# A change to a kernel

A Trainium2 kernel in raw Bass for eight cores. Each change is traced through the code before it is run; then its result is given, and at the end why.

## The inputs

From the reference program:

~~~python
kernel_name = 'mk_seq_postln_d1_jaxref_1024_22cbdc'
def setup_inputs(seed: int = 0):
    np.random.seed(seed)
    _w = jnp.asarray
    def _L0_attn_setup():
        import jax, jax.numpy as jnp
        import numpy as np
        DIM = 1024
        NUM_HEADS = 16
        NUM_GROUPS = 8
        def grouped_linear(x, w, b):
            B, N, Cin = x.shape
            G = w.shape[0]
            xg = x.reshape(B, N, G, Cin // G)
            out = jnp.einsum('bngi,gio->bngo', xg, w)
            out = out.reshape(B, N, -1)
            if b is not None:
                out = out + b
            return out
        key = jax.random.key(seed)
        k1, k2, k3, k4 = jax.random.split(key, 4)
        G = NUM_GROUPS
        x = jax.random.normal(k1, (2, 2048, DIM), dtype=jnp.float32)
        w_qkv = jax.random.normal(k2, (G, DIM // G, 3 * DIM // G), dtype=jnp.float32) * (DIM // G) ** (-0.5)
        w_proj = jax.random.normal(k3, (G, DIM // G, DIM // G), dtype=jnp.float32) * (DIM // G) ** (-0.5)
        b_proj = jax.random.normal(k4, (DIM,), dtype=jnp.float32) * 0.02
        return {'x': x, 'w_qkv': w_qkv, 'w_proj': w_proj, 'b_proj': b_proj}
    _L0_attn_in = _L0_attn_setup()
    def _L0_ffn_setup():
        import jax, jax.numpy as jnp
        import numpy as np
        HIDDEN = 1024
        INNER = 4096
        def _weight_quant(w):
            scale = 1.0 / jnp.clip(jnp.mean(jnp.abs(w)), 1e-05)
            wq = jnp.clip(jnp.round(w * scale), -1.0, 1.0) / scale
            return w + jax.lax.stop_gradient(wq - w)
        def _act_quant(x):
            scale = 127.0 / jnp.clip(jnp.max(jnp.abs(x), axis=-1, keepdims=True), 1e-05)
            xq = jnp.clip(jnp.round(x * scale), -128.0, 127.0) / scale
            return x + jax.lax.stop_gradient(xq - x)
        def _bitlinear(x, w):
            return jnp.einsum('bsi,oi->bso', _act_quant(x), _weight_quant(w))
        key = jax.random.key(seed)
        k0, k1, k2, k3 = jax.random.split(key, 4)
        x = jax.random.normal(k0, (4, 2048, HIDDEN), dtype=jnp.float32)
        w_gate = jax.random.normal(k1, (INNER, HIDDEN), dtype=jnp.float32) / np.sqrt(HIDDEN)
        w_up = jax.random.normal(k2, (INNER, HIDDEN), dtype=jnp.float32) / np.sqrt(HIDDEN)
        w_down = jax.random.normal(k3, (HIDDEN, INNER), dtype=jnp.float32) / np.sqrt(INNER)
        return {'x': x, 'w_gate': w_gate, 'w_up': w_up, 'w_down': w_down}
    _L0_ffn_in = _L0_ffn_setup()
    _d = {
        "L0_attn_x": _L0_attn_in["x"],
        "L0_attn_w_qkv": _L0_attn_in["w_qkv"],
        "L0_attn_w_proj": _L0_attn_in["w_proj"],
        "L0_attn_b_proj": _L0_attn_in["b_proj"],
        "L0_ffn_w_gate": _L0_ffn_in["w_gate"],
        "L0_ffn_w_up": _L0_ffn_in["w_up"],
        "L0_ffn_w_down": _L0_ffn_in["w_down"],
    }
    _x0 = _d["L0_attn_x"]
    _d["L0_attn_x"] = jax.random.normal(jax.random.fold_in(jax.random.key(seed), 1), (8, 2048, 1024), dtype=_x0.dtype)
    del _x0
    return _d
~~~

## The kernel

This version passes the check below. Parts that the changes do not touch are left out, as marked.

~~~python
import contextlib
from collections import deque
import numpy as np
import concourse.bass as bass
import concourse.mybir as mybir
from concourse.bass_utils import run_bass_kernel_spmd
F32 = mybir.dt.float32
BF16 = mybir.dt.bfloat16
FP16 = mybir.dt.float16
FP8 = mybir.dt.float8e4
I32 = mybir.dt.int32
I8 = mybir.dt.int8
# ... lines 13 to 17 left out
RND = 1536.0
BASE = 16512
LIMIT = 229344
NSTEP = 512
FIRST_SUM = 14
HALF = NSTEP // 2
PIECES = ((2, 0), (0, 0), (5, 0), (2, 1), (5, 1), (2, 2), (5, 2), (2, 3), (5, 3), (0, 1), (0, 2), (0, 3))
# ... lines 25 to 30 stand in the diff
    return P, qc, kc
class Schedule:
    def __init__(self):
        self.units = []
        self.place = {}
        self.counts = {}
        self.bank_user = {}
        self.slot_user = {}
        self.unit = 0
        self.now = 0
        self.step = 0
        self.later = []
# ... lines 43 to 45 left out
        self.bg = deque()
        self.bg_credit = 0.0
        self.pend = deque()
        self.d_done = 0
        self.pair_i = 0
        self.pairs = [(6, 7)]
        self.loaded = 0
        self.done_loads = set()
        self.slot_load = {}
        self.hold = True
# ... lines 56 to 61 stand in the diff
        self.slots_at_t0 = None
        self.slots_at_d0 = None
        self.make()
    def put(self, *unit):
        self.units.append(unit)
    def count(self, what, key, by=1):
        n = self.counts.get(what, 0)
        self.place[(what, key)] = n
        self.counts[what] = n + by
    def n(self, what, key):
        return self.place[(what, key)] + 1
    def take_bank(self, b, key):
        before = self.bank_user.get(b)
        self.bank_user[b] = key
        return 0 if before is None else self.n("evac", before)
    def weight_order(self):
        order = []
        xgroups = {0: 3, 8: 6, 16: 1, 26: 4, 36: 7}
        sums = [("sum", 1, k) for k in range(32)] + [("sum", 0, k) for k in range(22, 32)]
        ns = 0
        for n, (_, w, k) in enumerate(sums):
# ... lines 83 to 177 left out
        w, k, b, what = self.second.popleft()
# ... lines 179 to 183 left out
    def total(self, w, b):
        key = ("wtot", w)
        free = self.take_bank(b, key)
# ... lines 187 to 199 left out
        while (w, k) not in self.tern:
# ... lines 201 to 207 left out
    def run_later(self, force=False):
        again = True
        while again:
            again = False
            for n, (when, what, x) in enumerate(self.later):
                if force or when <= self.now:
                    self.later.pop(n)
                    if what == "mult":
                        self.count("mult", x)
                        self.put("mult", x)
                    elif self.gu_on:
                        self.totals.append(x)
                    else:
                        self.unit += 1
                        self.total(x, 6 + (self.unit - 1) % 2)
                    again = True
                    break
    def qkv(self, p, what, j):
        key = (p, what, j)
        b = 6 + self.unit % 2
        self.unit += 1
        free = self.take_bank(b, key)
# ... lines 230 to 241 left out
    def att_steps(self):
        i = self.step
        if i >= NSTEP:
            return
        for k in range(2):
            if i + 2 + k < NSTEP:
                self.put("st", i + 2 + k)
        if i >= HALF:
            self.count("pv", i)
            self.place[("pv", i + 1)] = self.place[("pv", i)]
            self.put("pv2", i)
            if i % 16 == 14:
                self.norm(i // 16)
        for k in range(2):
            self.now += 1
            if i < HALF:
                self.count("pv", i + k)
                self.put("pv1", i + k)
                if (i + k) % 16 == 15:
                    self.norm(i // 16)
            self.step += 1
            self.run_later()
            P, qc, kc = step_of(i + k)
            if qc == 0 and kc == 4 and 8 <= P + 1 < 16:
                self.put("pair", P + 1)
# ... lines 267 to 274 left out
    def bgstep(self, us):
        left = us + self.bg_credit
        while self.bg and left > 0:
            cost, *unit = self.bg.popleft()
            left -= cost
            kind, t = unit[0], unit[1]
            if kind == "ln0" or kind == "ln1":
                self.count("lnA", (kind, t), 1 if kind == "ln0" else LN_STATS + 1)
            elif kind == "x0":
                self.count("lnA", (kind, t))
            elif kind == "x1":
                self.count("lnA", (kind, t), 6)
            elif kind == "x2":
                self.count("lnA", (kind, t), 2)
            elif kind == "yn0" or kind == "yn1":
                self.count("lnB", (kind, t), 1 if kind == "yn0" else LN_STATS + 1)
            elif kind == "yn2":
                self.count("lnB", (kind, t))
            elif kind == "hmax":
# ... lines 294 to 303 stand in the diff
    def turn(self):
        while self.pend and self.pend[0][0] < self.d_done + 2:
            t, c = self.pend.popleft()
            self.put("hT", t, c)
            self.hT.add((t, c))
    def proj(self, t, hf):
        key = ("proj", t, hf)
        free = self.take_bank(6 + hf, key)
        self.count("proj", (t, hf))
# ... lines 313 to 316 left out
    def gu(self, t, oc, tick):
# ... lines 318 to 321 left out
        for w, b in ((0, gb), (1, ub)):
            key = ("gu", t, oc, w)
            free = self.take_bank(b, key)
            self.put("gu0", t, oc, w, b, free)
            tick(0.62)
            self.count("gu", (t, oc, w))
            self.count("evac", key)
            self.put("gu1", t, oc, w, b)
            if w == 1:
                self.bg.append((0.7, "hmax", t, oc))
# ... lines 332 to 339 stand in the diff
        self.put("sd", t)
        self.count("sd", t)
        for hf in range(2):
            key = ("down", t, hf)
            free = self.take_bank(pr[hf], key)
            for g in range(8):
                if g == 7:
                    self.count("down", (t, hf))
                    self.count("evac", key)
                self.put("down", t, hf, g, pr[hf], free)
                tick(1.1)
# ... lines 351 to 356 stand in the diff
        self.last_limit = [None] * 4
        self.last_abs = 32
        self.wgen = self.weight_units()
        for n, (g, j) in enumerate(PIECES):
            if n < 2:
                self.count("xcast_v", (g, j))
# ... lines 363 to 378 left out
        for i in range(0, 268, 2):
            P = i // 32
# ... lines 381 to 411 left out
        assert not todo
        while self.bg:
            self.bgstep(1.0)
# ... lines 415 to 428 stand in the diff
            acc[0] += rate
# ... lines 430 to 435 stand in the diff
            if not self.wdone:
                self.credit = min(self.credit + 0.8, 2.0)
                if self.credit > 0:
# ... lines 439 to 455 stand in the diff
                if t + 1 < 16:
                    self.put("xb", t + 1)
                    if t + 2 < 16 and (t + 2) // 8 == t // 8:
                        self.put("at", t + 2)
            elif kind == "GU":
                for oc in range(8):
                    self.need_weights(1, 8 * (oc // 2) + 7)
# ... lines 463 to 468 stand in the diff
                        self.need_weights(2, k)
                    self.slots_at_d0 = dict(self.slot_user)
                self.put("xp", t)
            else:
                while (t, 3) not in self.hT:
                    self.bgstep(1.0)
                self.down(t, tick)
        while self.bg:
# ... lines 477 to 480 left out
    def lacks(self, sem, n):
        if n <= self.value.get(sem.name, 0):
            return False
        self.value[sem.name] = n
        return True
class Signals:
    def __init__(self, ctx, nc):
        def one(name):
            return ctx.enter_context(nc.semaphore(name))
        def some(name, n):
# ... lines 491 to 503 stand in the diff
        self.kl, self.vl, self.ql = some("kl", 2), some("vl", 2), some("ql", 2)
        self.at = some("at", 2)
        self.xb, self.atl, self.xps, self.xqT = some("xb", 2), some("atl", 2), some("xps", 2), some("xqT", 2)
        self.hqT = [some(f"hqT{b}_", 4) for b in range(2)]
        self.y2l, self.yst = some("y2l", 2), some("yst", 2)
def build():
    nc = bass.Bass("TRN2", target_bir_lowering=False)
    ctx = contextlib.ExitStack()
    xT_d = nc.dram_tensor("xT", [8, 128, 2048], F32, kind="ExternalInput")
# ... lines 513 to 516 left out
    w_d = [nc.dram_tensor(n, [32, 128, 1024], F32, kind="ExternalInput")
# ... lines 518 to 524 left out
    off = [BASE]
    def alloc(name, shape, dtype, at=None):
        nbytes = mybir.dt.size(dtype)
        for d in shape[1:]:
            nbytes *= d
        nbytes = (nbytes + 31) // 32 * 32
        if at is None:
            at = off[0]
            off[0] = at + nbytes
        assert at + nbytes <= LIMIT, f"SBUF overflow: {name} {at + nbytes}"
        return nc.alloc_sbuf_tensor_at(name, list(shape), dtype, offset=at), at
    W_sb, W_o = [], []
    for n in ("wgq", "wuq", "wdq"):
        t_, wo = alloc(n, [128, 32, 1024], FP8)
# ... lines 539 to 547 stand in the diff
    AT = [alloc(f"AT{i}", [128, 7, 128], BF16)[0] for i in range(2)]
    blo, _ = alloc("blo", [128, 1024], BF16, at=off[0] - 3584)
    b3, _ = alloc("b3", [128, 1024], BF16)
    onesb, _ = alloc("onesb", [128, 128], BF16)
    wproj_sb, _ = alloc("wproj_sb", [128, 1024], BF16)
    XB = [alloc(f"XB{i}", [128, 1024], F32)[0] for i in range(2)]
    XQ, XQo = alloc("XQ", [128, 1024], BF16)
    XQh, _ = alloc("XQh", [128, 1024], FP16, at=XQo)
    G1 = [alloc(f"G1{i}", [128, 1024], I8)[0] for i in range(4)]
    xqT = []
    for i in range(2):
        t_, o_ = alloc(f"xqT{i}", [128, 8, 128], BF16)
        xqT.append(t_)
        if i == 0:
            QS, _ = alloc("QS", [128, 2, 1024], BF16, at=o_)
# ... lines 563 to 568 left out
    bmid, _ = alloc("bmid", [128, 1024], BF16, at=XQo)
    h_sb, hh_sb, h_o = [], [], []
# ... lines 571 to 575 left out
    wqkv_sb, _ = alloc("wqkv_sb", [128, 3072], BF16, at=h_o[0])
    hqT, hqT_o = [], []
    for i in range(2):
        t_, o_ = alloc(f"hqT{i}", [128, 32, 128], BF16)
        hqT.append(t_)
        hqT_o.append(o_)
    Y2, Y2_o = [], []
    for i in range(2):
# ... lines 584 to 589 stand in the diff
    RC = alloc("RC", [128, 16], F32)[0]
    RS = alloc("RS", [128, 16], F32)[0]
    ones, _ = alloc("ones", [128, 128], F32)
    asum, _ = alloc("asum", [128, 96], F32)
    wst, _ = alloc("wst", [128, 24], F32)
    lnA, _ = alloc("lnA", [128, 32], F32)
    lnB, _ = alloc("lnB", [128, 32], F32)
    tsc, _ = alloc("tsc", [128, 16], F32)
    csc, _ = alloc("csc", [128, 16], F32)
    sdc, _ = alloc("sdc", [128, 16], F32)
    hm, _ = alloc("hm", [128, 32], F32)
# ... lines 601 to 607 left out
    ps = ctx.enter_context(nc.psum_tensor("ps", [128, 4096], F32))
    def bank(i, n=1):
        return ps[:, 512 * i: 512 * (i + n)]
    S = Signals(ctx, nc)
# ... lines 612 to 617 left out
    def of_tile(t):
        return 16 * (t // 2 + 1)
    def stored(p):
        return 16 * (p // 2 + 1)
    def rows_stored(P):
        return 16 * (P + 1 - P // 8)
# ... lines 624 to 627 left out
    with nc.Block() as block:
        @block.sync
        def _(e):
# ... lines 631 to 635 left out
            def slot_free(user):
                if user is None:
                    return
                what, key = user
# ... lines 640 to 654 left out
                if what == "wmul_a" and w.lacks(S.wmul_a, v):
                    e.wait_ge(S.wmul_a, v)
                if what == "qkv" and w.lacks(S.qkv, v):
                    e.wait_ge(S.qkv, v)
            for kind, *a in units:
                if kind == "wload":
# ... lines 661 to 663 left out
                    src = xT_d[wi][:, 1024 * k:1024 * k + 1024] if o[0] == "x" else w_d[wi][k]
                    e.dma_start(stage[s][:, :], src).then_inc(S.stg[s], 16)
                elif kind == "xb":
                    t, = a
                    if t >= 2:
                        e.wait_ge(S.lnA, n("lnA", ("x2", t - 2)))
                        e.wait_ge(S.xps[t % 2], of_tile(t - 2))
# ... lines 671 to 681 left out
                        e.wait_ge(S.qst[0], stored(6))
                        e.wait_ge(S.qst[1], stored(7))
                    e.dma_start_transpose(xqT[t % 2][:, :, :], XQ[:, :]).then_inc(S.xqT[t % 2], 16)
                elif kind == "hT":
# ... lines 686 to 692 stand in the diff
                        for s in ((6, 7), (2, 3))[b]:
                            slot_free(plan.slots_at_t0[s])
                    e.dma_start_transpose(hqT[b][:, 8 * c:8 * c + 8, :],
                                          h_sb[b][:, 1024 * c:1024 * c + 1024]).then_inc(S.hqT[b][c], 16)
                elif kind == "xp":
                    t, = a
                    b = t % 2
                    e.wait_ge(S.xps[b], of_tile(t))
                    if t < 2:
                        slot_free(plan.slots_at_d0[t])
                    else:
                        e.wait_ge(S.yst[b], of_tile(t - 2))
                    e.dma_start(Y2[b][:, :], xp_s[128 * t:128 * t + 128, :]).then_inc(S.y2l[b], 16)
                elif kind == "yn2":
                    t, = a
                    e.wait_ge(S.lnB, n("lnB", ("yn2", t)))
                    e.dma_start(y_d[128 * t:128 * t + 128, :], Y2[t % 2][:, :]).then_inc(S.yst[t % 2], 16)
            for b in range(2):
                e.wait_ge(S.yst[b], of_tile(14))
        @block.scalar
        def _(e):
# ... lines 714 to 716 left out
            for i, co in enumerate((1024, 0, 2048)):
                e.copy(wqkv_sb[:, co:co + 256], stage[6][:, 256 * i:256 * i + 256])._wait_ge(
                    S.w0[i], 16).then_inc(S.wcopy, 1)
            blocks = 0
            for kind, *a in units:
                if kind == "st":
                    i, = a
                    e.activation(P_sb[i % 4][:, :], bank(2 * (i % 2), 2), AF.Exp, bias=-C0,
                                 scale=0.125)._wait_ge(S.st, i + 1).then_inc(S.exp, 1)
                elif kind == "wsum" and a[0][1] == 2:
                    o, = a
                    _, _, k, s, _ = o
                    if w.lacks(S.tern, n("tern", (1, 31))):
                        e.wait_ge(S.tern, n("tern", (1, 31)))
# ... lines 731 to 735 left out
                elif kind == "wmul" and a[0][1] == 2:
                    o, b, _, limited, _ = a
                    _, wi, k, s, loaded = o
                    if limited is not None and w.lacks(S.tern, n("tern", limited)):
                        e.wait_ge(S.tern, n("tern", limited))
                    if w.lacks(S.wstat, 5):
                        e.wait_ge(S.wstat, 5)
                    i = e.activation(G1[b][:, :], stage[s][:, :], AF.Identity, bias=0.0, scale=wst[:, 18:19])
# ... lines 744 to 749 stand in the diff
                    blocks += 1
                    if w.lacks(S.lnA, n("lnA", ("x1", t)) + 3):
                        e.wait_ge(S.lnA, n("lnA", ("x1", t)) + 3)
                    if blocks > 2:
                        before = divmod(8 * t + oc - 2, 8)
                        e.wait_ge(S.evac, n("evac", ("gu", *before, 1)))
                    e.activation(T_sb[j][:, :], bank(b), AF.Tanh, bias=0.0, scale=tsc[:, t:t + 1])._wait_ge(
                        S.gu, n("gu", (t, oc, 0))).then_inc(S.tanh, 1)
        @block.vector
        def _(e):
# ... lines 760 to 764 left out
            def rsqrt(ln, var, out, s, v):
                x, y, a = ln[:, var:var + 1], ln[:, out:out + 1], ln[:, out + 1:out + 2]
                xi, yi, ai = x.bitcast(I32), y.bitcast(I32), a.bitcast(I32)
                e.tensor_scalar(x, x, EPS, None, ALU.add)._wait_ge(s, v).then_inc(s, 1)
                e.tensor_scalar(ai, xi, 1, None, ALU.arith_shift_right)._wait_ge(s, v + 1).then_inc(s, 1)
                e.tensor_scalar(yi, ai, -1, 0x5F3759DF, ALU.mult, ALU.add)._wait_ge(s, v + 2).then_inc(s, 1)
                for r in range(3):
                    u = v + 3 + 3 * r
                    e.tensor_scalar(a, y, y, x, ALU.mult, ALU.mult)._wait_ge(s, u).then_inc(s, 1)
                    e.tensor_scalar(a, a, -0.5, 1.5, ALU.mult, ALU.add)._wait_ge(s, u + 1).then_inc(s, 1)
                    e.tensor_scalar(y, y, a, None, ALU.mult)._wait_ge(s, u + 2).then_inc(s, 1)
            blocks = 0
            for kind, *a in units:
                if kind == "qkv":
                    p, what, j, b, _ = a
                    buf = p % 2
                    if what == "v":
                        if p >= 2:
                            if w.lacks(S.pv, n("pv", 32 * (p - 2) + 31)):
                                e.wait_ge(S.pv, n("pv", 32 * (p - 2) + 31))
# ... lines 785 to 802 left out
                    e.tensor_copy(dst, bank(b))._wait_ge(S.qkv, n("qkv", (p, what, j))).then_inc(S.evac, 1)
                elif kind == "bias":
                    e.memset(b3[:, :], 0.0).then_inc(S.bias, 1)
                    e.wait_ge(S.bias0, 16)
                    e.tensor_copy(b3[0:1, :], bf[0:1, :])._wait_ge(S.bias, 1).then_inc(S.bias, 1)
                    e.tensor_tensor(bf[0:1, :], bf[0:1, :], b3[0:1, :], ALU.subtract)._wait_ge(
                        S.bias, 2).then_inc(S.bias, 1)
                    e.tensor_copy(bmid[0:1, :], bf[0:1, :])._wait_ge(S.bias, 3).then_inc(S.bias, 1)
# ... lines 811 to 905 left out
                elif kind == "proj":
                    t, hf, _ = a
                    b = t % 2
                    sl = slice(512 * hf, 512 * hf + 512)
# ... lines 910 to 946 left out
                elif kind == "x2":
                    t, = a
                    v = n("lnA", ("x2", t))
                    if t >= 1:
                        e.wait_ge(S.xqT[(t - 1) % 2], of_tile(t - 1))
                    e.tensor_scalar(XQh[:, :], XB[t % 2][:, :], lnA[:, 19:20], RND, ALU.mult, ALU.add)._wait_ge(
                        S.lnA, n("lnA", ("x1", t)) + 5).then_inc(S.lnA, 1)
                    e.tensor_scalar(XQ[:, :], XQh[:, :], -RND, None, ALU.add)._wait_ge(S.lnA, v).then_inc(S.lnA, 1)
                elif kind == "gu1":
                    t, oc, wi, b = a
                    T = T_sb[blocks % 2]
                    if wi == 0:
                        e.scalar_tensor_tensor(T[:, :], T[:, :], 1.0, bank(b), ALU.add, ALU.mult)._wait_ge(
                            S.tanh, blocks + 1).then_inc(S.evac, 1)
# ... lines 961 to 963 left out
                    if oc == 0 and t >= 2:
                        for c in range(4):
                            e.wait_ge(S.hqT[hb][c], of_tile(t - 2))
                    if oc == 0 and t == 0:
                        e.wait_ge(S.qkv, qkv_all)
                    if oc == 0 and t == 1:
                        for s in (4, 5):
                            what, key = plan.slots_at_t0[s]
                            if what == "wmul_p":
                                e.wait_ge(S.wmul_p, n("wmul_p", key))
                            else:
                                e.wait_ge(S.wmul_v, n("wmul_v", key))
                    if w.lacks(S.evac, n("evac", ("gu", t, oc, 0))):
                        e.wait_ge(S.evac, n("evac", ("gu", t, oc, 0)))
                    e.scalar_tensor_tensor(h_sb[hb][:, 512 * oc:512 * oc + 512], bank(b), csc[:, t:t + 1], T[:, :],
                                           ALU.mult, ALU.mult)._wait_ge(
                        S.gu, n("gu", (t, oc, 1))).then_inc(S.evac, 1)
                elif kind == "hmax":
                    t, oc = a
                    c = 8 * (t % 2) + oc
                    e.tensor_reduce(hm[:, c:c + 1], h_sb[t % 2][:, 512 * oc:512 * oc + 512], AX.X, ALU.max,
                                    apply_absolute_value=True)._wait_ge(
                        S.evac, n("evac", ("gu", t, oc, 1))).then_inc(S.hmax, 1)
                elif kind == "hscale":
# ... lines 988 to 990 left out
                    e.tensor_reduce(hm[:, 16:17], hm[:, c:c + 8], AX.X, ALU.max)._wait_ge(
                        S.hmax, n("hmax", (t, 7))).then_inc(S.hs, 1)
                    e.tensor_scalar(sdc[:, t:t + 1], hm[:, 16:17], 1e-5, None, ALU.max)._wait_ge(
                        S.hs, v).then_inc(S.hs, 1)
                    e.reciprocal(hm[:, 18:19], sdc[:, t:t + 1])._wait_ge(S.hs, v + 1).then_inc(S.hs, 1)
                    e.tensor_scalar(hm[:, 19:20], hm[:, 18:19], 127.0, None, ALU.mult)._wait_ge(
                        S.hs, v + 2).then_inc(S.hs, 1)
                elif kind == "hquant":
                    t, c = a
                    b = t % 2
                    v = n("hq", (t, c))
                    sl = slice(1024 * c, 1024 * c + 1024)
                    i = e.tensor_scalar(hh_sb[b][:, sl], h_sb[b][:, sl], hm[:, 19:20], RND, ALU.mult, ALU.add)
                    if w.lacks(S.hs, n("hs", t) + 3):
                        i._wait_ge(S.hs, n("hs", t) + 3)
# ... lines 1006 to 1011 stand in the diff
                        e.wait_ge(S.wstat, 6)
                    e.tensor_scalar(sdc[:, t:t + 1], sdc[:, t:t + 1], wst[:, 20:21], None, ALU.mult).then_inc(S.sd, 1)
                elif kind == "down" and a[2] == 7:
                    t, hf, _, b, _ = a
                    Y = Y2[t % 2]
                    sl = slice(512 * hf, 512 * hf + 512)
                    if hf == 0:
                        e.wait_ge(S.sd, n("sd", t))
                        e.wait_ge(S.y2l[t % 2], of_tile(t))
                    e.scalar_tensor_tensor(Y[:, sl], bank(b), sdc[:, t:t + 1], Y[:, sl], ALU.mult, ALU.add)._wait_ge(
                        S.down, n("down", (t, hf))).then_inc(S.evac, 1)
                elif kind == "yn0":
                    t, = a
                    e.bn_stats(lnB[:, 0:6], Y2[t % 2][:, 0:512])._wait_ge(
                        S.evac, n("evac", ("down", t, 0))).then_inc(S.lnB, 1)
                elif kind == "yn1":
                    t, = a
                    v = n("lnB", ("yn1", t))
                    e.bn_stats(lnB[:, 6:12], Y2[t % 2][:, 512:1024])._wait_ge(
                        S.evac, n("evac", ("down", t, 1))).then_inc(S.lnB, 1)
                    e.bn_aggr(lnB[:, 12:14], lnB[:, 0:12])._wait_ge(S.lnB, v).then_inc(S.lnB, 1)
                    rsqrt(lnB, 13, 14, S.lnB, v + 1)
                elif kind == "yn2":
                    t, = a
                    Y = Y2[t % 2]
                    e.tensor_scalar(Y[:, :], Y[:, :], lnB[:, 12:13], lnB[:, 14:15], ALU.subtract, ALU.mult)._wait_ge(
                        S.lnB, n("lnB", ("yn1", t)) + LN_STATS).then_inc(S.lnB, 1)
        @block.tensor
        def _(e):
# ... lines 1041 to 1049 left out
            def bank_free(v):
                if w.lacks(S.evac, v):
                    e.wait_ge(S.evac, v)
            for kind, *a in units:
                if kind == "qkv":
                    p, what, j, b, free = a
# ... lines 1056 to 1073 left out
                elif kind == "st":
# ... lines 1075 to 1092 left out
                    for h in range(2):
                        lo = 64 * h
# ... lines 1095 to 1126 left out
                elif kind == "pv2":
# ... lines 1128 to 1151 left out
                    m.then_inc(S.pv, 1)
                elif kind == "wtot":
                    wi, b, free = a
# ... lines 1155 to 1160 left out
                elif kind == "proj":
                    t, hf, free = a
                    b, bk = t % 2, 6 + hf
# ... lines 1164 to 1167 left out
                    if w.lacks(S.atl[b], of_tile(t)):
                        e.wait_ge(S.atl[b], of_tile(t))
# ... lines 1170 to 1175 left out
                    for j in range(4):
                        g = 4 * hf + j
                        src = AT[b][:, g, :] if g < 7 else AO7[:, 128 * (t % 8):128 * (t % 8) + 128]
# ... lines 1179 to 1181 left out
                elif kind == "gu0" or kind == "gu1":
                    t, oc, wi, b = a[:4]
                    half = int(kind == "gu1")
                    q, ol = divmod(oc, 2)
                    if half == 0:
                        if w.lacks(S.xqT[t % 2], of_tile(t)):
                            e.wait_ge(S.xqT[t % 2], of_tile(t))
                        bank_free(a[4])
                    for ic in range(4 * half, 4 * half + 4):
                        if w.lacks(S.tern, n("tern", (wi, 8 * q + ic))):
                            e.wait_ge(S.tern, n("tern", (wi, 8 * q + ic)))
                        m = e.matmul(bank(b), xqT[t % 2][:, ic, :],
                                     W_sb[wi][:, 8 * q + ic, 512 * ol:512 * ol + 512],
# ... lines 1195 to 1204 stand in the diff
                        if w.lacks(S.tern, n("tern", (2, jc))):
                            e.wait_ge(S.tern, n("tern", (2, jc)))
                        m = e.matmul(bank(b), hqT[t % 2][:, jc, :], W_sb[2][:, jc, 512 * hf:512 * hf + 512],
                                     start=(jc == 0), stop=(jc == 31))
                    if g == 7:
                        m.then_inc(S.down, 1)
        @block.gpsimd
        def _(e):
# ... lines 1213 to 1220 left out
            for i, (lo, hi) in enumerate(((256, 1024), (1280, 2048), (2304, 3072))):
                e.dma_start(wqkv_sb[:, lo:hi], wqkv_d[:, lo:hi]).then_inc(S.w1[i], 16)
            e.dma_start(wproj_sb[:, :], wproj_d[:, :]).then_inc(S.wproj, 16)
            for kind, *a in units:
                if kind == "bias":
                    e.wait_ge(S.bias, 6)
                    e.dma_start(b3[1:2, :], bmid[0:1, :]).then_inc(S.bias1, 16)
                    e.dma_start(b3[2:3, :], blo[0:1, :]).then_inc(S.bias1, 16)
                elif kind == "qkv" and a[2] == 3:
                    p, what = a[:2]
                    buf = p % 2
                    e.wait_ge(S.evac, n("evac", (p, what, 3)))
                    if what == "k":
                        e.dma_start(k_s[p], K_sb[buf][:, :]).then_inc(S.kst[buf], 16)
                    elif what == "v":
                        e.dma_start(v_s[p], V_sb[buf][:, :, :].rearrange("p k c -> p (k c)")).then_inc(S.vst[buf], 16)
                    else:
                        e.dma_start(q_s[p], QS[:, buf, :]).then_inc(S.qst[buf], 16)
                elif kind == "pair":
                    P, = a
# ... lines 1241 to 1244 left out
                    e.dma_start(K_sb[buf][:, :], k_s[p]).then_inc(S.kl[buf], 16)
                    if w.lacks(S.qst[buf], stored(p)):
                        e.wait_ge(S.qst[buf], stored(p))
                    e.dma_start(Q_sb[buf][:, :], q_s[p]).then_inc(S.ql[buf], 16)
                    e.wait_ge(S.pv, n("pv", 32 * (P - 2) + 31))
                    if w.lacks(S.vst[buf], stored(P - 2 if P < 10 else p)):
                        e.wait_ge(S.vst[buf], stored(P - 2 if P < 10 else p))
                    e.dma_start(V_sb[buf][:, :, :].rearrange("p k c -> p (k c)"), v_s[p]).then_inc(S.vl[buf], 16)
# ... lines 1253 to 1257 left out
                elif kind == "wmul" and not a[2] and a[0][1] < 2:
                    o, b, _, limited, _ = a
                    _, wi, k, s, loaded = o
                    if limited is not None and w.lacks(S.tern, n("tern", limited)):
                        e.wait_ge(S.tern, n("tern", limited))
                    if w.lacks(S.wstat, 2):
                        e.wait_ge(S.wstat, 2)
                    i = e.tensor_scalar(G1[b][:, :], stage[s][:, :], wst[:, 8 * wi + 2:8 * wi + 3], 1.0,
                                        ALU.mult, ALU.mult)
# ... lines 1267 to 1272 stand in the diff
                    p, qg, b = P % 8, 2 * (P // 8) + qc, u % 2
                    v = n("norm", u) + (NORM_A if u < 16 else NORM_B) - 1
                    if p == 7:
# ... lines 1276 to 1281 left out
                    if before >= 0:
                        e.wait_ge(S.at[qc], rows_stored(before))
# ... lines 1284 to 1286 left out
                    e.dma_start(at_s[4 * qg:4 * qg + 4, :, p, :].rearrange("t r q -> r t q"),
                                AO[b][:, :].rearrange("r (t q) -> r t q", t=4)).then_inc(S.at[qc], 16)
                elif kind == "at":
# ... lines 1290 to 1294 left out
                    if w.lacks(S.at[qg % 2], rows_stored(6 + 8 * (qg // 2))):
                        e.wait_ge(S.at[qg % 2], rows_stored(6 + 8 * (qg // 2)))
# ... lines 1297 to 1320 left out
~~~

## The check

Each version is built for the chip and then run in the instruction-level simulator with its race detector on. The run must end, and the outputs must be finite and agree with the reference within bounds. A version can fail by a data race, a semaphore race, a deadlock, NaN or inf, wrong values, a read of memory that it has not written, or a refusal by the build. The simulator fills memory that was never written with NaN and refuses most reads of bytes that still belong to an earlier tile. The race detector takes semaphore waits and drains, with what follows from them, as order. Queue order serves between TensorE's matmuls and transposes, except in the row-tile case below; on another engine it does not order a compute instruction's write after an earlier compute instruction's read, whatever the distance. It also counts as data races, when nothing orders them, two engines on one PSUM bank and 32-partition quadrant, reads included; two matmuls from different row tiles of one tiling mode into one bank and quadrant; and two Pool instructions in which different Q7 cores both read or both write the same 16 partitions, the cores being counted from each operand's start partition. A wait on an engine's compute instruction covers its earlier compute instructions. Most reads of SBUF or PSUM bytes last written under another tensor's name are refused, padding included.

## Change 1, to the kernel above

~~~diff
--- before.py
+++ after.py
@@ -25,6 +25,22 @@
 LN_STATS = 13
 LN_QUANT = 9
 NORM_A, NORM_B = 4, 9
+PRODUCTS = {
+    "P1": (("y", 0, 0),),
+    "P5": (("y", 1, 1), ("y", 0, 1)),
+    "P6": (("r",), ("ry", 0, 1)),
+    "P3": (("y", 0, 1),),
+    "P7": (("r",), ("ry", 1, 1), ("ry", 1, 0)),
+    "P2": (("y", 0, 0),),
+    "P4": (("y", 1, 0),),
+}
+RELEASE = {"P1": ("P6", 0), "P5": ("P5", 1), "P6": ("P6", 0), "P3": ("P3", 0), "P7": ("P7", 0), "P2": ("P2", 0),
+           "P4": ("P4", 0)}
+COMBINED = {"P5": 1, "P6": 2, "P7": 3, "P4": 4}
+SUMMED = {"P7": 0, "P5": 1, "P6": 2, "P3": 3}
+LAST = {(0, 0): ("P2", 0), (0, 1): ("P3", 0), (1, 0): ("P4", 0), (1, 1): ("P7", 1)}
+BEHIND = {("P6", 1): ("P6", 0), ("P3", 0): ("P6", 1), ("P7", 0): ("P6", 1), ("P7", 1): ("P7", 0),
+          ("P2", 0): ("P1", 0), ("P4", 0): ("P7", 2)}
 def step_of(i):
     P, r = divmod(i, 32)
     qc, kc = divmod(r, 16)
@@ -56,6 +72,7 @@
         self.stat = set()
         self.tern = set()
         self.hT = set()
+        self.sums = set()
         self.second = deque()
         self.g1_n = 0
         self.wdone = False
@@ -294,10 +311,17 @@
                 self.count("hmax", (t, unit[2]))
             elif kind == "hscale":
                 self.count("hs", t, 4)
+            elif kind == "hq0":
+                self.count("hqa", (t, unit[2]))
+            elif kind == "hq1":
+                self.count("hq", (t, unit[2]))
             elif kind == "hquant":
                 self.count("hq", (t, unit[2]), 2)
+            elif kind == "ds":
+                self.count("ds", (t, unit[2]))
+                self.sums.add((t, unit[2]))
             self.put(*unit)
-            if kind == "hquant":
+            if kind == "hquant" or kind == "hq1":
                 self.pend.append((t, unit[2]))
                 self.turn()
         self.bg_credit = min(0.0, left)
@@ -332,8 +356,12 @@
             tick(0.62)
         if oc == 7:
             self.bg.append((1.0, "hscale", t))
-            for c in range(4):
-                self.bg.append((0.75, "hquant", t, c))
+            if t < 8:
+                for c in range(4):
+                    self.bg.append((0.75, "hquant", t, c))
+            else:
+                self.bg.extend(((0.1, "hq0", t, 0), (0.1, "hq0", t, 1), (0.65, "hq1", t, 0), (0.1, "hq0", t, 2),
+                                (0.65, "hq1", t, 1), (0.1, "hq0", t, 3), (0.65, "hq1", t, 2), (0.65, "hq1", t, 3)))
     def down(self, t, tick):
         pr = self.pairs[self.pair_i % len(self.pairs)]
         self.pair_i += 1
@@ -351,6 +379,34 @@
         self.d_done = t + 1
         self.turn()
         self.bg.extend(((0.62, "yn0", t), (2.6, "yn1", t), (0.8, "yn2", t)))
+    def down_pair(self, t, tick):
+        banks = [b for k in range(4) for b in self.pairs[(self.pair_i + k) % 4]]
+        self.pair_i += 4
+        for k in range(2):
+            self.put("sd", t + k)
+            self.count("sd", t + k)
+        for bk, p in zip(banks, PRODUCTS):
+            key = ("dd", t, *RELEASE[p])
+            free = self.take_bank(bk, key)
+            for g in range(4):
+                if g == 3:
+                    self.count("dd", (t, p))
+                    if p == "P1":
+                        self.count("rc", t)
+                    for i in range(len(PRODUCTS[p])):
+                        self.count("evac", ("dd", t, p, i))
+                self.put("dd", t, p, g, bk, free)
+                tick(1.1)
+            if p == "P2" or p == "P4":
+                k = int(p == "P4")
+                for hf in range(2):
+                    self.place[("evac", ("down", t + k, hf))] = self.place[("evac", ("dd", t, *LAST[(k, hf)]))]
+                self.bg.extend(((0.62, "yn0", t + k), (2.6, "yn1", t + k), (0.8, "yn2", t + k)))
+        self.d_done = t + 2
+        self.turn()
+    def combine(self, i):
+        self.count("tm", i)
+        self.put("tm", i)
     def make(self):
         self.order = self.weight_order()
         self.loads = [o for o in self.order if len(o) == 5 and o[4]]
@@ -415,14 +471,14 @@
         self.gu_on = True
         seq = [("P", 1), ("GU", 0), ("P", 2), ("GU", 1), ("P", 3), ("GU", 2), ("P", 4), ("GU", 3)]
         seq += [("X", 0), ("D", 0), ("X", 1), ("D", 1)]
-        for t in range(4, 7):
+        for t in range(4, 6):
             seq += [("P", t + 1), ("GU", t), ("X", t - 2), ("D", t - 2)]
-        seq += [("GU", 7), ("X", 5), ("D", 5), ("X", 6), ("D", 6), ("P", 8), ("X", 7), ("D", 7)]
+        seq += [("P", 7), ("GU", 6), ("GU", 7), ("E", 0), ("X", 4), ("D", 4), ("P", 8), ("X", 5), ("D", 5)]
         seq += [("P", 9), ("GU", 8)]
-        for t in range(9, 15):
-            seq += [("P", t + 1), ("GU", t), ("X", t - 1), ("D", t - 1)]
-        seq += [("GU", 15), ("X", 14), ("D", 14), ("X", 15), ("D", 15)]
-        n_q = 7 * 2 + 8 * 32 + 6 * 16
+        for t in (6, 8, 10):
+            seq += [("P", t + 4), ("GU", t + 3), ("X", t), ("X", t + 1), ("DD", t), ("P", t + 5), ("GU", t + 4)]
+        seq += [("X", 12), ("X", 13), ("DD", 12), ("GU", 15), ("X", 14), ("D", 14), ("X", 15), ("D", 15)]
+        n_q = 7 * 2 + 8 * 32 + 4 * 16
         rate = (NSTEP - self.step) / (n_q - 4.0)
         acc = [0.0]
         def tick(us):
@@ -430,6 +486,8 @@
             if acc[0] >= 2.0 and self.step < NSTEP:
                 acc[0] -= 2.0
                 self.att_steps()
+            if self.step >= 484 and "tm" not in self.counts:
+                self.combine(0)
             if self.step >= NSTEP:
                 self.now += 1
                 self.run_later()
@@ -439,17 +497,18 @@
                     self.weight_step()
             self.bgstep(us)
         for kind, t in seq:
-            if kind == "P":
+            if kind == "E":
+                while self.step < NSTEP:
+                    self.att_steps()
+                while self.later:
+                    self.run_later(force=True)
+                while self.bg:
+                    self.bgstep(1.0)
+                self.put("at", 8)
+                self.put("at", 9)
+            elif kind == "P":
                 if t == 8:
-                    while self.step < NSTEP:
-                        self.att_steps()
-                    while self.later:
-                        self.run_later(force=True)
-                    while self.bg:
-                        self.bgstep(1.0)
                     self.pairs = [(6, 7), (0, 1), (2, 3), (4, 5)]
-                    self.put("at", 8)
-                    self.put("at", 9)
                 for hf in range(2):
                     self.proj(t, hf)
                     tick(0.3)
@@ -463,6 +522,17 @@
                     if t == 0 and oc == 7:
                         self.slots_at_t0 = dict(self.slot_user)
                     self.gu(t, oc, tick)
+                    if t == 8 and oc < 3:
+                        self.combine(oc + 1)
+                    if t in (9, 11, 13, 14) and oc == 3:
+                        for i in range(4):
+                            self.bg.append((1.2, "ds", t - 3 if t < 14 else 12, i))
+            elif kind == "DD":
+                while (t, 3) not in self.sums:
+                    self.bgstep(1.0)
+                self.down_pair(t, tick)
+                if t == 12:
+                    self.combine(4)
             elif kind == "X":
                 if t == 0:
                     for k in range(32):
@@ -491,13 +561,16 @@
             return [one(f"{name}{i}") for i in range(n)]
         self.qkv, self.st, self.pv, self.acc = one("qkv"), one("st"), one("pv"), one("acc")
         self.wtot, self.proj, self.gu, self.down = one("wtot"), one("proj"), one("gu"), one("down")
+        self.dd = one("dd")
         self.wcopy, self.exp, self.tanh, self.wabs = one("wcopy"), one("exp"), one("tanh"), one("wabs")
-        self.wmul_a = one("wmul_a")
+        self.wmul_a, self.hqa = one("wmul_a"), one("hqa")
+        self.rc = one("rc")
         self.xcast_v, self.bias, self.wsum, self.wred = one("xcast_v"), one("bias"), one("wsum"), one("wred")
         self.wstat, self.wmul_v, self.tern, self.evac = one("wstat"), one("wmul_v"), one("tern"), one("evac")
         self.norm, self.lnA, self.lnB, self.hmax = one("norm"), one("lnA"), one("lnB"), one("hmax")
-        self.hs, self.hq, self.sd = one("hs"), one("hq"), one("sd")
+        self.hs, self.hq, self.sd, self.ds = one("hs"), one("hq"), one("sd"), one("ds")
         self.ones, self.xcast, self.wmul_p, self.mult = one("ones"), one("xcast"), one("wmul_p"), one("mult")
+        self.tm = one("tm")
         self.w0, self.x0, self.w1, self.stg = some("w0_", 3), some("x0_", 12), some("w1_", 3), some("stg", 30)
         self.bias0, self.bias1, self.wproj = one("bias0"), one("bias1"), one("wproj")
         self.kst, self.vst, self.qst = some("kst", 2), some("vst", 2), some("qst", 2)
@@ -539,9 +612,16 @@
         W_sb.append(t_)
         W_o.append(wo)
     xT_sb, _ = alloc("xT_sb", [128, 8, 2048], BF16, at=wo)
-    K_sb = [alloc(f"K{i}", [128, 2048], BF16)[0] for i in range(2)]
-    V_sb = [alloc(f"V{i}", [128, 16, 128], BF16)[0] for i in range(2)]
-    Q_sb = [alloc(f"Q{i}", [128, 1024], BF16)[0] for i in range(2)]
+    T1, T1_o = alloc("T1", [128, 16, 512], FP8, at=off[0])
+    T2, _ = alloc("T2", [128, 16, 512], FP8, at=T1_o + 8192)
+    T4, _ = alloc("T4", [128, 16, 512], FP8, at=T1_o + 16384)
+    S2, _ = alloc("S2", [128, 16, 128], FP16, at=T1_o + 24576)
+    R, _ = alloc("R", [128, 512], F32, at=T1_o + 28672)
+    K_sb, V_sb, Q_sb = [], [], []
+    for i in range(2):
+        K_sb.append(alloc(f"K{i}", [128, 2048], BF16)[0])
+        V_sb.append(alloc(f"V{i}", [128, 16, 128], BF16)[0])
+        Q_sb.append(alloc(f"Q{i}", [128, 1024], BF16)[0])
     P_sb = [alloc(f"P{i}", [128, 1024], BF16)[0] for i in range(4)]
     AO = [alloc(f"AO{i}", [128, 512], BF16)[0] for i in range(2)]
     AO7 = alloc("AO7", [128, 1024], BF16)[0]
@@ -584,6 +664,8 @@
         t_, o_ = alloc(f"Y2{i}", [128, 1024], F32)
         Y2.append(t_)
         Y2_o.append(o_)
+    S3, S3_o = alloc("S3", [128, 16, 128], BF16, at=off[0])
+    S4, _ = alloc("S4", [128, 16, 128], FP16, at=S3_o + 4096)
     U_sb = [alloc(f"U{i}", [128, 512], F32)[0] for i in range(2)]
     RB = alloc("RB", [128, 512], F32)[0]
     DT = alloc("DT", [128, 512], F32)[0]
@@ -686,7 +768,11 @@
                     t, c = a
                     b = t % 2
                     e.wait_ge(S.hq, n("hq", (t, c)) + 1)
-                    if t >= 2:
+                    if t >= 8:
+                        v = n("dd", (t - 2 - b, "P4"))
+                        if w.lacks(S.dd, v):
+                            e.wait_ge(S.dd, v)
+                    elif t >= 2:
                         if w.lacks(S.down, n("down", (t - 2, 1))):
                             e.wait_ge(S.down, n("down", (t - 2, 1)))
                     else:
@@ -744,6 +830,22 @@
                     if loaded:
                         i._wait_ge(S.stg[s], loads(o))
                     i.then_inc(S.wmul_a, 1)
+                elif kind == "dd" and a[1] == "P1" and a[2] == 3:
+                    t, _, _, b, _ = a
+                    if t == 6:
+                        for k in range(2):
+                            e.wait_ge(S.at[k], rows_stored(14))
+                    else:
+                        e.wait_ge(S.evac, n("evac", ("dd", t - 2, "P7", 2)))
+                    e.copy(R[:, :], bank(b))._wait_ge(S.dd, n("dd", (t, "P1"))).then_inc(S.rc, 1)
+                elif kind == "hq0":
+                    t, c = a
+                    b = t % 2
+                    sl = slice(1024 * c, 1024 * c + 1024)
+                    i = e.activation(hh_sb[b][:, sl], h_sb[b][:, sl], AF.Identity, bias=RND, scale=hm[:, 19:20])
+                    if w.lacks(S.hs, n("hs", t) + 3):
+                        i._wait_ge(S.hs, n("hs", t) + 3)
+                    i.then_inc(S.hqa, 1)
                 elif kind == "gu1" and a[2] == 0:
                     t, oc, _, b = a
                     j = blocks % 2
@@ -1006,6 +1108,56 @@
                     i.then_inc(S.hq, 1)
                     e.tensor_scalar(h_sb[b][:, sl], hh_sb[b][:, sl], -RND, None, ALU.add)._wait_ge(
                         S.hq, v).then_inc(S.hq, 1)
+                elif kind == "hq1":
+                    t, c = a
+                    sl = slice(1024 * c, 1024 * c + 1024)
+                    e.tensor_scalar(h_sb[t % 2][:, sl], hh_sb[t % 2][:, sl], -RND, None, ALU.add)._wait_ge(
+                        S.hqa, n("hqa", (t, c))).then_inc(S.hq, 1)
+                elif kind == "ds":
+                    t, i = a
+                    lo, hi = slice(0, 16), slice(16, 32)
+                    if i == 0:
+                        if w.lacks(S.mult, n("mult", 31)):
+                            e.wait_ge(S.mult, n("mult", 31))
+                        for b in range(2):
+                            for c in range(2):
+                                e.wait_ge(S.hqT[b][c], of_tile(t))
+                        e.tensor_tensor(S3[:, :, :], hqT[0][:, lo, :], hqT[1][:, lo, :], ALU.subtract).then_inc(S.ds, 1)
+                    elif i == 1:
+                        for c in range(2, 4):
+                            e.wait_ge(S.hqT[1][c], of_tile(t))
+                        e.tensor_tensor(hqT[1][:, lo, :], hqT[1][:, lo, :], hqT[1][:, hi, :], ALU.add)._wait_ge(
+                            S.ds, n("ds", (t, 0))).then_inc(S.ds, 1)
+                    elif i == 2:
+                        e.tensor_tensor(S2[:, :, :], hqT[1][:, lo, :], hqT[0][:, lo, :], ALU.subtract)._wait_ge(
+                            S.ds, n("ds", (t, 1))).then_inc(S.ds, 1)
+                    else:
+                        for c in range(2, 4):
+                            e.wait_ge(S.hqT[0][c], of_tile(t))
+                        e.tensor_tensor(S4[:, :, :], hqT[0][:, hi, :], S2[:, :, :], ALU.subtract)._wait_ge(
+                            S.ds, n("ds", (t, 2))).then_inc(S.ds, 1)
+                elif kind == "dd" and a[2] == 3:
+                    t, p, _, b, _ = a
+                    for i, (what, *x) in enumerate(PRODUCTS[p]):
+                        if (p, i) in BEHIND:
+                            e.wait_ge(S.evac, n("evac", ("dd", t, *BEHIND[(p, i)])))
+                        if what != "r":
+                            k, hf = x
+                            Y, sl = Y2[k], slice(512 * hf, 512 * hf + 512)
+                            if w.lacks(S.sd, n("sd", t + k)):
+                                e.wait_ge(S.sd, n("sd", t + k))
+                            if w.lacks(S.y2l[k], of_tile(t)):
+                                e.wait_ge(S.y2l[k], of_tile(t))
+                            src = bank(b) if what == "y" else R[:, :]
+                            step = e.scalar_tensor_tensor(Y[:, sl], src, sdc[:, t + k:t + k + 1], Y[:, sl],
+                                                          ALU.mult, ALU.add)
+                        else:
+                            if w.lacks(S.rc, n("rc", t)):
+                                e.wait_ge(S.rc, n("rc", t))
+                            step = e.tensor_tensor(R[:, :], bank(b), R[:, :], ALU.add)
+                        if i == 0:
+                            step._wait_ge(S.dd, n("dd", (t, p)))
+                        step.then_inc(S.evac, 1)
                 elif kind == "sd":
                     t, = a
                     if w.lacks(S.wstat, 6):
@@ -1195,10 +1347,44 @@
                                      start=(ic == 0), stop=(ic == 7))
                     if half == 1:
                         m.then_inc(S.gu, 1)
+                elif kind == "dd":
+                    t, p, g, b, free = a
+                    if g == 0:
+                        bank_free(free)
+                        if p in COMBINED and w.lacks(S.tm, COMBINED[p]):
+                            e.wait_ge(S.tm, COMBINED[p])
+                    Wd = W_sb[2]
+                    for jc in range(4 * g, 4 * g + 4):
+                        hi = 16 + jc
+                        need = None
+                        if p == "P1":
+                            lhs, rhs, need = hqT[0][:, jc, :], Wd[:, jc, 0:512], (0, jc // 8)
+                        elif p == "P2":
+                            lhs, rhs, need = hqT[0][:, hi, :], Wd[:, hi, 0:512], (0, hi // 8)
+                        elif p == "P3":
+                            lhs, rhs = S4[:, jc, :], Wd[:, hi, 512:1024]
+                        elif p == "P4":
+                            lhs, rhs, need = hqT[1][:, hi, :], T4[:, jc, :], (1, hi // 8)
+                        elif p == "P5":
+                            lhs, rhs = hqT[1][:, jc, :], T1[:, jc, :]
+                        elif p == "P6":
+                            lhs, rhs = S2[:, jc, :], T2[:, jc, :]
+                        else:
+                            lhs, rhs = S3[:, jc, :], Wd[:, jc, 512:1024]
+                        if need is not None:
+                            if w.lacks(S.hqT[need[0]][need[1]], of_tile(t)):
+                                e.wait_ge(S.hqT[need[0]][need[1]], of_tile(t))
+                        elif w.lacks(S.ds, n("ds", (t, SUMMED[p]))):
+                            e.wait_ge(S.ds, n("ds", (t, SUMMED[p])))
+                        m = e.matmul(bank(b), lhs, rhs, start=(jc == 0), stop=(jc == 15))
+                    if g == 3:
+                        m.then_inc(S.dd, 1)
                 elif kind == "down":
                     t, hf, g, b, free = a
                     if g == 0:
                         bank_free(free)
+                        if t >= 14 and w.lacks(S.tm, n("tm", 4)):
+                            e.wait_ge(S.tm, n("tm", 4))
                     for jc in range(4 * g, 4 * g + 4):
                         if w.lacks(S.hqT[t % 2][jc // 8], of_tile(t)):
                             e.wait_ge(S.hqT[t % 2][jc // 8], of_tile(t))
@@ -1267,6 +1453,27 @@
                     if loaded:
                         i._wait_ge(S.stg[s], loads(o))
                     i.then_inc(S.wmul_p, 1)
+                elif kind == "tm":
+                    i, = a
+                    Wd = W_sb[2]
+                    b11, b12 = Wd[:, 0:16, 0:512], Wd[:, 0:16, 512:1024]
+                    b21, b22 = Wd[:, 16:32, 0:512], Wd[:, 16:32, 512:1024]
+                    if i == 0:
+                        e.wait_ge(S.pv, n("pv", 32 * 14 + 31))
+                        e.wait_ge(S.tern, max(n("tern", (2, k)) for k in range(32)))
+                        e.tensor_tensor(T1[:, :, :], b12, b11, ALU.subtract, saturate=False).then_inc(S.tm, 1)
+                    elif i == 1:
+                        e.wait_ge(S.pv, n("pv", NSTEP - 1))
+                        e.tensor_tensor(T2[:, :, :], b22, T1[:, :, :], ALU.subtract, saturate=False)._wait_ge(S.tm, 1).then_inc(S.tm, 1)
+                    elif i == 2:
+                        e.wait_ge(S.tm, 1)
+                        e.tensor_tensor(b12, b22, b12, ALU.subtract, saturate=False)._wait_ge(
+                            S.down, n("down", (5, 1))).then_inc(S.tm, 1)
+                    elif i == 3:
+                        e.tensor_tensor(T4[:, :, :], b21, T2[:, :, :], ALU.subtract, saturate=False)._wait_ge(S.tm, 2).then_inc(S.tm, 1)
+                    else:
+                        e.tensor_tensor(b12, b22, b12, ALU.subtract, saturate=False)._wait_ge(
+                            S.dd, n("dd", (12, "P7"))).then_inc(S.tm, 1)
                 elif kind == "mult":
                     u, = a
                     P, qc = divmod(u, 2)
~~~

### Trace

1. Hunks, in the diff's order.
- Constants: `PRODUCTS`, `RELEASE`, `COMBINED`, `SUMMED`, `LAST`, `BEHIND` describe seven products over two row tiles.
- `Schedule`: the set `sums`; counts for `hq0`, `hq1`, `ds`; for t >= 8, `gu` queues `hq0`/`hq1` instead of `hquant`.
- `down_pair`: eight banks from four pairs, seven products of four groups; counts `dd`, `rc`, `evac`. `combine` counts `tm`.
- `make`: new `seq`; `E` ends attention after GU 7; DD for t = 6, 8, 10, 12.
- `Signals`: `dd`, `hqa`, `rc`, `ds`, `tm`.
- SBUF: K, V, Q reordered; `T1`, `T2`, `T4`, `S2`, `R` overlay K0 through AO1; `S3`, `S4` overlay U, RB, DT.
- Sync: `hT` for t >= 8 waits on `dd`.
- Scalar: the copy of P1 to `R`, and `hq0`.
- Vector: `hq1`, `ds`, and the `dd` evacuations.
- Tensor: `dd` matmuls; `down` for t >= 14 waits `tm`.
- Pool: five `tm` combinations of `W_sb[2]`.

2. Algebra. With A11, A12 the halves of `hqT[0]` and A21, A22 those of `hqT[1]`, `ds` gives S3 = A11-A21, S1 = A21+A22 in place, S2 = S1-A11, S4 = A12-S2. Pool gives T1 = B12-B11, T2 = B22-T1, T3 = B22-B12 over b12, T4 = B21-T2. Then C11 = P1+P2, C12 = P1+P6+P5+P3, C21 = P1+P6+P7+P4, C22 = P1+P6+P7+P5. `PRODUCTS` adds exactly these, `R` being P1, then P1+P6, then plus P7. Quantized values are at most about 128, so S1 and S3 reach 256 (exact in BF16) and S2 and S4 stay under 2048 (exact in FP16). The T values stay within ±4 for ternary weights and fit FP8. No wrong value here.

3. Overlays. K 4096, V 4096, Q 2048 bytes: K0+V0 = 8192 is T1. T2 spans Q0, K1 and half of V1; T4 the rest of V1, Q1, P0, P1 (up to 24576); S2 takes P2, P3; R takes AO0, AO1 (2 x 1024). Does T1 overwrite K0 too early? `e.wait_ge(S.pv, n("pv", 32 * 14 + 31))` covers step 479, the last use of buffer 0, as P = 15 uses buffer 1. T2 waits for pv 511, and T4 follows on the same engine. R for t = 6 waits for both `S.at` stores of AO. `S3`+`S4` = 8192 bytes = U0, U1, RB, DT; `ds` 0 waits mult 31. The bodies of norm and mult are partly left out. Each new name is written in full before it is read.

4. `tm` counts: combine(0) to combine(4) give 1 to 5. T2 waits 1, T4 waits 2, T3 waits 1 and `down` (5,1). PE asks 1, 2, 3, 4 for P5, P6, P7, P4, and `n("tm", 4)` = 5 for D 14. Can T3 destroy b12 for a plain `down`? D 5 is the last before DD 6, and combine(4) restores b12 as B22-T3 after `dd` (12,P7). Could Pool wait for a `tern` that stands behind it in its own queue? X 0 forces all 32 `need_weights(2, k)`, long before step 484. That circle does not exist.

5. Buffer `hqT`: for t = 8 and 9, `v = n("dd", (t - 2 - b, "P4"))` names (6,P4). P4 is the last PE read of the pair, and PE waited for the `ds` steps that read `hqT`. `turn` holds tile 8 until `d_done` = 8, set after the pair. For t = 14 and 15 the key is (12,P4), also present.

6. Banks in `down_pair`: 8 distinct banks, zipped with 7 products. P1's bank is released by ("P6", 0), which waits `S.rc` and follows P1's own vector step. P5 is released by its second read, P6 and P7 by their "r". A later PE write is therefore behind every reader.

7. Who reads P1's bank, and when? Scalar: `e.copy(R[:, :], bank(b))._wait_ge(S.dd, n("dd", (t, "P1"))).then_inc(S.rc, 1)`. Vector, for the same `("dd", t, "P1", 3, b, free)`: `PRODUCTS["P1"]` is `(("y", 0, 0),)`, so `src = bank(b)` feeds `scalar_tensor_tensor`, with `step._wait_ge(S.dd, n("dd", (t, p)))`. Both wait for the same value of `S.dd` and read the same 512 columns on all 128 partitions.

8. Is there an order between these two reads? `BEHIND` has no entry ("P1", 0). The "y" branch waits `S.sd` (Vector's own) and `S.y2l` (a DMA); `S.rc` is asked only in the "r" branch, first at P6. On the other side, Scalar waits for t = 6 on `S.at`, and for t = 8 on `evac` of ("dd", 6, "P7", 2), an older Vector step that does not cover P1's evacuation at t = 8. So neither read follows the other. The Trainium skill's PSUM page says that two different engines on one bank and quadrant collide, ScalarE read with VectorE read included. The check counts reads too. This holds at the first pair, t = 6, and again at 8, 10, 12.

9. Remaining accesses to `R`. P6 "r" waits rc. P6 "ry" is behind ("P6", 0). P7 "r" is behind ("P6", 1). P7 "ry" is behind ("P7", 0), and its second is in order after a wait already made. The next Scalar copy waits ("P7", 2), the last reader. The Y chains: P5's (0,1), then P6's (0,1) behind ("P6", 0), then P3 behind ("P6", 1), and P2 behind ("P1", 0); a wait covers earlier Vector steps. These close.

10. `hq0` on Scalar waits `hs` + 3, thus after the `hmax` reads; `hq1` waits `hqa`. Whether `bias=RND` needs a constant registered in left-out lines, and whether the builder takes `saturate=False`, cannot be seen. The Trainium skill lists immediates for bias as legal.

11. Weighing. The pair algebra, overlays and counts hold on the printed lines. The certain fault is the unordered Scalar and Vector read of P1's bank, met first at DD 6, once the build is through. A refusal by the build over an unseen builder rule is possible but has no printed line behind it. The forecast is a data race on a PSUM bank.

Verdict before the run: it fails with a data race (chance of passing: 8 in 100).

### Result

The version failed with a data race.

~~~text
PsumBankConflict: PSUM bank conflict (core 0): DVE READ(ps) and the earlier Activation READ(ps) both use PSUM bank 2, partitions 0-31, and nothing orders them: the earlier instruction is Activation instruction #669 and engine DVE is only synchronized with Activation instructions through #667.
Prior Instruction I-1639 : ACT TensorCopy wait:S[dd]>=1 out=[dt.float32@R_51_set:[[512, 128], [1, 512]]] in=[dt.float32@ps_set+1024:[[4096, 128], [1, 512]]]  update:S[rc]++1
Current Instruction I-3265 : DVE TensorScalarPtr wait:S[dd]>=1 out=[dt.float32@Y20_93_set:[[1024, 128], [1, 512]]] in=[dt.float32@ps_set+1024:[[4096, 128], [1, 512]], dt.float32@sdc_110_set+6:[[16, 128], [1, 1]], dt.float32@Y20_93_set:[[1024, 128], [1, 512]]] op0=AluOpType.mult reverse0=False op1=AluOpType.add reverse1=False apply_transpose=False is_tensor_scalar_addr=False is_scalar_tensor_tensor=True is_tensor_tensor_scan=False negate_second_output=False  update:S[evac]++1
~~~

## Trying a fix

Steps 7 and 8 found this. `Activation READ(ps)` #669 is the copy into `R`; the DVE read is `("y", 0, 0)` of P1, at the same `ps_set+1024`, bank 2. Both wait only for `S[dd]>=1`. DVE must wait for `S.rc`, the copy's own increment, before P1.

~~~diff
--- before.py
+++ after.py
@@ -1139,4 +1139,6 @@
                 elif kind == "dd" and a[2] == 3:
                     t, p, _, b, _ = a
+                    if p == "P1" and w.lacks(S.rc, n("rc", t)):
+                        e.wait_ge(S.rc, n("rc", t))
                     for i, (what, *x) in enumerate(PRODUCTS[p]):
                         if (p, i) in BEHIND:
~~~

Each P1 read on Vector now follows Scalar's copy of the same pair, at t = 6, 8, 10 and 12. No count changes. The copy waits only for P1's own matmuls and for older work: the `S.at` stores or P7 of the preceding pair, so no circle arises. P6 needed the same `S.rc` value already. Later pairs, the restored b12 and the final values have not yet been run; a hidden fault there is the main risk. Chance of passing: 82 in 100.

The patched version deadlocked.

~~~text
DeadlockException: Deadlock detected!
simulate(): machine quiescent with 7 timeline(s) still parked — deadlock:
  Core 0: DVE waits for SP, SP waits for DVE.
  Core 0: DVE is stuck at I-3384 (EventSemaphore, just before kernel.py:1014): xb0 (Sem202) is 96 and must be >= 112. SP I-688 (DMACopy, kernel.py:753) would add 16, but comes 4 instructions after I-684, where SP is stuck; 1 more instruction would add to it.
  Core 0: SP is stuck at I-684 (EventSemaphore, just before kernel.py:781): hq (Sem129) is 72 and must be >= 73. DVE I-3392 (TensorScalarPtr, kernel.py:1114) would add 1, but comes 8 instructions after I-3384, where DVE is stuck; 23 more instructions would add to it.
[cut]
~~~

### A second try, on top of the first

The first fault is gone: the run went past P1, and a deadlock that it hid now shows. DVE I-3384 needs `xb0` >= 112, the load of tile 12. SP would issue it in I-688, but SP is stuck at I-684 on `hq` >= 73. The message is cut after that. The `hT` unit waits for `n("hq", (t, c)) + 1`, right for `hquant`, which increments twice. The change gives `hq1` one increment. Tiles 0 to 7 make 64 counts, so (9, 3) has place 71 and is done at 72, yet its transpose asks 73, the first `hq1` of tile 10. DVE reaches that I-3392 only after I-3384. A repair must add the extra count only for t < 8; an added increment would alter the quantizer instead. Tile 15's last wait would otherwise never be met.

~~~diff
--- before.py
+++ after.py
@@ -768,5 +768,5 @@
                     t, c = a
                     b = t % 2
-                    e.wait_ge(S.hq, n("hq", (t, c)) + 1)
+                    e.wait_ge(S.hq, n("hq", (t, c)) + int(t < 8))
                     if t >= 8:
                         v = n("dd", (t - 2 - b, "P4"))
~~~

For t >= 8 the transpose waits for exactly its own `hq1`, 72 for (9, 3), whose write to `h_sb` it reads; SP then reaches the load of tile 12. Tiles below 8 keep their value. The wait still covers the chunk, so no race should appear. What remains untried is pairs 8 to 12, the restored b12, tiles 14 and 15, and the numerical comparison; any of these may hold another fault. Chance of passing: 80 in 100.

The patched version passed the check.

The pass confirms both patches together: Scalar's copy now precedes Vector's read of P1's bank, and each late transpose waits for its own chunk. It does not prove the change on a chip, where the patched version was not run. The patches cure both faults; the first gives up the overlap of the two reads, which was the fault. The second try's "an added increment would alter the quantizer" is false: `then_inc` raises a count and changes no quantized value, so two increments on `hq1`, counted as two in `Schedule`, would also have matched the old wait.

## Why change 1 failed

Two engines may read one PSUM bank and quadrant only in an order of their own. The check and the Trainium skill's PSUM page say so: on trn2 overlapping reads raise `PSUM_COLLISION` and mostly return wrong data. Before the change, `gu1` waited on `S.tanh`, and `+ 1` matched `hquant`'s two increments. A wait must name a count that covers its own unit and that is reached without work that stands behind the wait: a larger value than the unit's own asks for later work, and a smaller one may pass too early.

The trace in hindsight. The forecast was right. Steps 7 and 8 decided it. Step 11 is false in "The pair algebra, overlays and counts hold" as to the counts alone: step 5 checked only the `dd` key of `hT` and passed over `e.wait_ge(S.hq, n("hq", (t, c)) + 1)`. The first try's run shows that this stalls as early as the last transpose of tile 9, because Vector waits for the load of tile 12, which stands behind it on Sync, before it reaches the next `hq1`. Step 10's doubts over `bias=RND` and `saturate=False` close, since the patched version passed. Steps 3 and 4 leaned partly on left-out lines.

To carry over. When a change adds a second reader on another engine to a PSUM bank and quadrant, check for an order between the two readers themselves, since sharing a wait on the producing matmul gives none. When the number of a unit's increments changes, recheck every wait value on its semaphore, fixed terms such as `+ 1` included.
